# A change to a kernel

A Trainium2 kernel in raw Bass. Each change is traced through the code before it is run; then its result is given, and at the end why.

## The inputs

From the reference program:

~~~python
kernel_name = 'mk_perceiver_d1_seqx_r4_1c950a'
~~~

The reference program's inputs, by name, type and shape:

~~~text
x: float32 [64, 64, 256]
ctx_1024: float32 [64, 256, 256]
L0_xattn_Wq: float32 [256, 256]
L0_xattn_bq: float32 [256]
L0_xattn_Wkv: float32 [512, 256]
L0_xattn_bkv: float32 [512]
L0_xattn_q_gamma: float32 [16]
L0_xattn_q_beta: float32 [16]
L0_xattn_k_gamma: float32 [16]
L0_xattn_k_beta: float32 [16]
L0_xattn_Wproj: float32 [256, 256]
L0_xattn_bproj: float32 [256]
L0_attn_Wq: float32 [256, 256]
L0_attn_bq: float32 [256]
L0_attn_Wk: float32 [256, 256]
L0_attn_bk: float32 [256]
L0_attn_Wv: float32 [256, 256]
L0_attn_bv: float32 [256]
L0_attn_Wo: float32 [256, 256]
L0_attn_bo: float32 [256]
L0_attn_J_attn: float32 [16, 16, 16]
L0_attn_lambda_attn: float32 []
L0_ffn_router_w: float32 [256, 16]
L0_ffn_gate_w: float32 [16, 256, 128]
L0_ffn_up_w: float32 [16, 256, 128]
L0_ffn_down_w: float32 [16, 128, 256]
L0_ffn_shared_gate_w: float32 [256, 256]
L0_ffn_shared_up_w: float32 [256, 256]
L0_ffn_shared_down_w: float32 [256, 256]
~~~

## The kernel

This version passes the check below. Parts that the changes do not touch are left out, as marked.

~~~python
from contextlib import ExitStack
import numpy as np
import concourse.bass as bass
from concourse import mybir
ALU = mybir.AluOpType
ACT = mybir.ActivationFunctionType
AX = mybir.AxisListType
F32 = mybir.dt.float32
BF16 = mybir.dt.bfloat16
F32R = mybir.dt.float32r
I32 = mybir.dt.int32
U32 = mybir.dt.uint32
P = 128
DIM = 256
H, HD = 16, 16
B, N, M = 64, 64, 256
TOK = B * N
TILES = TOK // P
KD = DIM // P
HG = P // HD
G = H // HG
QG = 4
HP = H // 2
E, F = 16, 128
PAIRS = 2 * TOK
SLOTS = PAIRS // P + E
DEEP = 4
EPS = 1e-5
MASKED = -1e30
MAGIC = 1597463007.0
C_XT, C_Q = 1, 2
C_K, C_V = (0, 3), (4, 5)
C_USES, C_BANKS = 6, 2
A_QT, A_KT = 0, (1, 2)
A_MAX = 3
A_S = 11
A_OT = 19
A_USES, A_BANKS = 20, 2
B_XT, B_QK, B_V, B_QJ = 0, 1, 2, 3
B_S, B_PT, B_O = (4, 5), (6, 7), (8, 9)
B_WO, B_HT, B_GU, B_ST, B_Y = 10, 11, 12, 13, 14
B_USES, B_BANKS = 15, 3
class Event:
    def __init__(self, sem, k=1, per=1):
        self.sem, self.k, self.per = sem, k, per
    def of(self, tile):
        return tile * self.per + self.k
def freed(eng, event, tile, buffers=1):
    if not isinstance(tile, int) or tile >= buffers:
        eng.wait_ge(event.sem, tile * event.per + (event.k - buffers * event.per))
def ahead(eng, event, j, lag):
    if not isinstance(j, int) or j >= lag:
        eng.wait_ge(event.sem, event.of(j - lag))
def column(t, j):
    return t[:, j:j + 1] if isinstance(j, int) else t[:, bass.ds(j, 1)]
def row(t, j):
    return t[:, j, :] if isinstance(j, int) else t[:, bass.ds(j, 1), :].rearrange("p o m -> p (o m)")
def block_of(t, j):
    return t[j] if isinstance(j, int) else t[bass.ds(j, 1), :, :].rearrange("o p m -> p (o m)")
def perceiver_block(nc, w, out):
    x, ctxT = w["x"], w["ctxT"]
    with ExitStack() as ctx:
        def sb(name, shape, dt=F32):
            return ctx.enter_context(nc.sbuf_tensor(name, shape, dt))
        def sem(name):
            return ctx.enter_context(nc.semaphore(name))
# ... lines 67 to 70 left out
        wa = {n: sb("wa_" + n, [P, KD, DIM]) for n in "qkvo"}
        jmix = sb("jmix", [P, QG, P])
        w_route = sb("w_route", [P, KD, E])
        ws_gu = sb("ws_gu", [P, KD, 2 * DIM])
        ws_down = sb("ws_down", [P, KD, DIM])
        cols = sb("cols", [P, 15])
# ... lines 77 to 83 left out
        before = sb("before", [P, P])
# ... lines 85 to 125 left out
        x1T = sb("x1T", [P, KD, P])
# ... lines 127 to 178 left out
        rows_d = nc.dram_tensor("normalised_rows", (TOK, DIM), F32, kind="Internal").ap()
        base_d = nc.dram_tensor("rows_without_experts", (TOK, DIM), F32, kind="Internal").ap()
        y_d = nc.dram_tensor("expert_rows", (SLOTS * P, DIM), F32, kind="Internal").ap()
        ringC = ctx.enter_context(nc.psum_tensor("ringC", [P, C_BANKS, 512], F32))
        ringA = ctx.enter_context(nc.psum_tensor("ringA", [P, A_BANKS, 512], F32))
        oA = ctx.enter_context(nc.psum_tensor("oA", [P, 512], F32))
        ringB = ctx.enter_context(nc.psum_tensor("ringB", [P, B_BANKS, 512], F32))
        def bankA(u):
            return ringA[:, u % A_BANKS, :]
        def bankC(u):
            return ringC[:, u % C_BANKS, :]
        def bankB(u):
            return ringB[:, u % B_BANKS, :]
        def ring(name, banks, uses):
            full = [sem(f"full{name}{k}") for k in range(banks)]
            free = [sem(f"free{name}{k}") for k in range(banks)]
            return ([Event(full[u % banks], u // banks + 1, uses // banks) for u in range(uses)],
                    [Event(free[u % banks], u // banks + 1, uses // banks) for u in range(uses)])
        fullC, freeC = ring("C", C_BANKS, C_USES)
        fullA, freeA = ring("A", A_BANKS, A_USES)
        fullB, freeB = ring("B", B_BANKS, B_USES)
        def claim(pe, free, banks, u, tile):
            if u >= banks:
                pe.wait_ge(free[u - banks].sem, free[u - banks].of(tile))
            else:
                freed(pe, free[u + len(free) - banks], tile)
        def claimA(pe, u, tile):
            claim(pe, freeA, A_BANKS, u, tile)
        def claimC(pe, u, tile):
            claim(pe, freeC, C_BANKS, u, tile)
        def claimB(pe, u, tile):
            claim(pe, freeB, B_BANKS, u, tile)
        x1_ready, x2_ready, su_ready, qkT_ready = freeA[A_OT], freeB[B_WO], freeB[B_GU], freeB[B_QK]
# ... lines 212 to 229 left out
        def chain(name, *steps):
            one = sem(name)
            return {n: Event(one, k + 1, len(steps)) for k, n in enumerate(steps)}
# ... lines 233 to 253 left out
        def bank(k):
            return ringC[:, k, :] if k < 2 else ringA[:, k - 2, :] if k < 4 else oA[:, :] if k == 4 else ringB[:, k - 5, :]
        block = ctx.enter_context(nc.Block())
        def rounds(eng, count, body, drain=0):
            for c in range(DEEP):
                body(c, c, 0)
            with eng.Fori(1, count // DEEP) as n:
                for c in range(DEEP):
                    body(n * DEEP + c, c, n)
            for c in range(drain):
                body(count + c, c, count // DEEP)
        def tiles(eng, step):
            for e in range(5):
                step(*(e - lag if e >= lag else None for lag in range(5)), (e - 1) % 2)
            with eng.Fori(2, TILES // 2 - 1) as n:
                for odd in range(2):
                    step(*(n * 2 + (odd + 1 - lag) for lag in range(5)), odd)
            for e in range(TILES - 1, TILES + 4):
                step(*(e - lag if e - lag < TILES else None for lag in range(5)), (e - 1) % 2)
# ... lines 273 to 275 left out
        def _(sp):
            def load(dst, src, done=weights_in):
                sp.dma_start(dst, src).then_inc(done, 16)
            def halves(name):
                return w[name].rearrange("(k p) n -> p k n", p=P)
            def load_cross_weights():
                load(cols[:, :], w["cols"])
                load(rows[:, :, :], w["rows"].partition_broadcast(P))
                load(wx_kv_in, halves("wx_kv"))
                load(wx_q[:, :, :], halves("wx_q"))
                load(wx_o[:, :, :], w["wx_o"])
                load(wa["o"][:, :, :], halves("wa_o"))
                load(ident[:, :], w["ident"])
                load(headmask[:, :], w["headmask"])
            def load_self_weights():
                for dst, name in ((wa["q"], "wa_q"), (wa["k"], "wa_k"), (wa["v"], "wa_v"), (w_route, "w_route"),
                                  (ws_down, "ws_down")):
                    load(dst[:, :, :], halves(name), self_weights_in)
                load(ws_gu[:, :, 0:DIM], halves("ws_gate"), self_weights_in)
                load(ws_gu[:, :, DIM:2 * DIM], halves("ws_up"), self_weights_in)
                load(jmix[:, :, :], w["jmix"], self_weights_in)
                load(quadmask[:, :], w["quadmask"], self_weights_in)
                load(causal[:, :], w["causal"], self_weights_in)
            def load_expert_weights():
                load(before[:, :], w["before"], expert_weights_in)
                load(numbers[:, :], w["numbers"].partition_broadcast(P), expert_weights_in)
                load(lane_no[:, :], w["lane_no"], expert_weights_in)
                load(w_down[:, :, :], w["e_down"].rearrange("e f d -> f e d"), expert_weights_in)
                for k in range(KD):
                    for half, name in enumerate(("e_gate", "e_up")):
                        load(w_gu[:, k, :, half * F:(half + 1) * F], w[name][:, k * P:(k + 1) * P, :].rearrange("e p f -> p e f"),
                             expert_weights_in)
            def load_tile(c):
                freed(sp, ev["ct_rest_ready"], c)
                for k in range(KD):
                    here = ctx_d[c, k] if isinstance(c, int) else \
                        ctx_d[bass.ds(c, 1), k, :, :, :].rearrange("o p b m -> p (o b) m")
                    sp.dma_start(ct_in[:, k, :, :], here).then_inc(ctx_in[k], 16)
                freed(sp, ev["xn_ready"], c)
                freed(sp, ev["xres_ready"], c)
                sp.dma_start(xt[:, :], block_of(x_d, c)).then_inc(x_in, 16)
            def step(e, c, a, b, d, s):
                if e is not None:
                    load_tile(e)
                if isinstance(e, int) and e == 0:
                    load_self_weights()
                if isinstance(e, int) and e == 2:
                    load_expert_weights()
                if d is not None:
                    sp.wait_ge(ev["h_ready"].sem, ev["h_ready"].of(d))
                    sp.dma_start(block_of(rows_t, d), h[:, :]).then_inc(h_out, 16)
                    sp.wait_ge(freeB[B_Y].sem, freeB[B_Y].of(d))
                    sp.dma_start(block_of(base_t, d), base[:, :]).then_inc(base_out, 16)
            rows_t = rows_d.rearrange("(t p) d -> t p d", p=P)
# ... lines 330 to 334 left out
            def store_y(j, c, n):
                sp.wait_ge(ev["y_ready"].sem, ev["y_ready"].of(j))
                sp.dma_start(block_of(y_t, j), y[:, c, :]).then_inc(y_out[c], 16)
            rounds(sp, SLOTS, store_y)
            def store_out(t, c, n):
                ahead(sp, ev["half_summed"], t, DEEP)
                sp.dma_start(base4[:, c, :], block_of(base_t, t)).then_inc(base_in[c], 16)
                if not isinstance(t, int) or t >= 2:
                    store_last(t - 2, (c - 2) % DEEP, n)
            def store_last(t, c, n):
                sp.wait_ge(ev["res_ready"].sem, ev["res_ready"].of(t))
                sp.dma_start(block_of(out_t, t), res[:, c, :]).then_inc(out_done[c], 16)
# ... lines 347 to 353 left out
        def _(pe):
            pe.wait_ge(setup_dve, 1)
            for side, wo in ((0, wx_o), (1, wa["o"])):
                for k in range(2):
                    mm = pe.matmul(ringA[:, side, 0:DIM], bcol[:, 2 * side + k, :], wo[:, k, :], start=(k == 0), stop=(k == 1))
            mm.then_inc(setup_pe, 1)
            pe.wait_ge(weights_set, 1)
            def context_product(c, s, u, jj, part, halves=(0, 1)):
                if 0 in halves:
                    claimC(pe, u, c)
                if u == C_K[0] and 0 in halves:
                    pe.wait_ge(ev["ct_rest_ready"].sem, ev["ct_rest_ready"].of(c))
                for half in halves:
                    j = 2 * jj + half
                    for k in range(KD):
                        for n, (left, right) in enumerate(((ct, wx_kv), (ct, wx_kv_rest), (ct_rest, wx_kv))):
                            mm = pe.matmul(bankC(u)[:, half * DIM:(half + 1) * DIM],
                                           left[:, s, k, j // 2, (j % 2) * P:(j % 2 + 1) * P],
                                           right[:, k, part * DIM:(part + 1) * DIM],
                                           start=(k == 0 and n == 0), stop=(k == 1 and n == 2))
                if 1 in halves:
                    mm.then_inc(fullC[u].sem, 1)
            def turn(claim_, u, bank, full, src, tile):
                claim_(pe, u, tile)
                for k in range(KD):
                    mm = pe.transpose(bank(u)[:, k * P:(k + 1) * P], src[:, k * P:(k + 1) * P], ident[:, :])
                mm.then_inc(full[u].sem, 1)
            def project(claim_, u, bank, full, lhs, rhs, tile, n=DIM):
                claim_(pe, u, tile)
                for k in range(KD):
                    mm = pe.matmul(bank(u)[:, 0:n], lhs(k), rhs[:, k, 0:n], start=(k == 0), stop=(k == 1))
                mm.then_inc(full[u].sem, 1)
            def keys_turned(a, g):
                claimA(pe, A_KT[g], a)
                if g == 0:
                    pe.wait_ge(ev["kn23_ready"].sem, ev["kn23_ready"].of(a))
                for j in range(4):
                    mm = pe.transpose(bankA(A_KT[g])[:, j * P:(j + 1) * P], kn[:, j, g * P:(g + 1) * P], ident[:, :])
                mm.then_inc(fullA[A_KT[g]].sem, 1)
            def rough_scores(a, rounds_):
                for r in rounds_:
                    b, g, half = r // 4, r // 2 % 2, r % 2
                    u = A_MAX + r
                    claimA(pe, u, a)
                    if r == 0:
                        pe.wait_ge(freeA[A_KT[1]].sem, freeA[A_KT[1]].of(a))
                    if r in (0, 2):
                        pe.wait_ge(ev[f"qbdb{g}_ready"].sem, ev[f"qbdb{g}_ready"].of(a))
                    for c in range(2):
                        hh = 4 * half + 2 * c
                        mm = pe.matmul(bankA(u)[:, c * M:(c + 1) * M], qbdb[:, g, b, hh:hh + 2, :].rearrange("p a n -> p (a n)"),
                                       kTb[:, g, b * M:(b + 1) * M], start=True, stop=True)
                    mm.then_inc(fullA[u].sem, 1)
            def scores(a, r):
                b, g, mc = r // 4, r // 2 % 2, r % 2
                u = A_S + r
                claimA(pe, u, a)
                pe.matmul(bankA(u), kT[:, g, b * M + mc * P:b * M + (mc + 1) * P],
                          qbd[:, g, b, :, :].rearrange("p a n -> p (a n)"), start=True, stop=False)
                pe.wait_ge(ev[f"shift{b}_ready"].sem, ev[f"shift{b}_ready"].of(a))
                pe.matmul(bankA(u), negones[:, :], shift[:, b, 4 * g:4 * g + 4, :].rearrange("p a n -> p (a n)"),
                          start=False, stop=True).then_inc(fullA[u].sem, 1)
            def weighted(a, q):
                b, g = q // 2, q % 2
                pe.wait_ge(freeA[A_S + 2 * q + 1].sem, freeA[A_S + 2 * q + 1].of(a))
                if q == 0:
                    freed(pe, ev["on1_ready"], a)
                if q == 2:
                    pe.wait_ge(ev["on0_ready"].sem, ev["on0_ready"].of(a))
                for p4 in range(4):
                    hp = 4 * g + p4
                    for mc in range(2):
                        mm = pe.matmul(oA[:, hp * 34:hp * 34 + 33], pt[:, q % 2, mc, p4 * P:(p4 + 1) * P],
                                       va[:, 2 * b + mc, hp, 0:33], start=(mc == 0), stop=(mc == 1))
                mm.then_inc(ev[f"pv{q}"].sem, 1)
            def heads_turned(a):
                claimA(pe, A_OT, a)
                for b in range(2):
                    pe.wait_ge(ev[f"on{b}_ready"].sem, ev[f"on{b}_ready"].of(a))
                    mm = pe.transpose(bankA(A_OT)[:, b * P:(b + 1) * P], on[:, b, :, :].rearrange("p a d -> p (a d)"), ident[:, :])
                mm.then_inc(fullA[A_OT].sem, 1)
            def self_qk(b):
                if isinstance(b, int) and b == 0:
                    pe.wait_ge(self_weights_in, 16 * 10)
                claimB(pe, B_QK, b)
                pe.wait_ge(freeB[B_XT].sem, freeB[B_XT].of(b))
                for s, wt in enumerate((wa["q"], wa["k"])):
                    for g in range(G):
                        at = (s * G + g) * P
                        for k in range(KD):
                            mm = pe.matmul(bankB(B_QK)[:, at:at + P], wt[:, k, g * P:(g + 1) * P], x1T[:, k, :],
                                           start=(k == 0), stop=(k == 1))
                mm.then_inc(fullB[B_QK].sem, 1)
            def self_mix(b):
                if isinstance(b, int) and b == 0:
                    pe.wait_ge(self_weights_set, 1)
                claimB(pe, B_QJ, b)
                pe.wait_ge(ev["q4_ready"].sem, ev["q4_ready"].of(b))
                for q4 in range(QG):
                    mm = pe.matmul(bankB(B_QJ)[:, q4 * P:(q4 + 1) * P], jmix[:, q4, :], qk4[:, 0, q4, :], start=True, stop=True)
                mm.then_inc(fullB[B_QJ].sem, 1)
            def self_scores(b, g):
                claimB(pe, B_S[g], b)
                pe.wait_ge(bdt_ready.sem, bdt_ready.of(b))
                pe.wait_ge(qkT_ready.sem, qkT_ready.of(b))
                for p4 in range(4):
                    q4, j = 2 * g + p4 // 2, p4 % 2
                    for bb in range(2):
                        at = (p4 * 2 + bb) * N
                        mm = pe.matmul(bankB(B_S[g])[:, at:at + N],
                                       bd[:, q4, bb, 2 * j:2 * j + 2, :].rearrange("p a n -> p (a n)"),
                                       qk4[:, 1, q4, bb * N:(bb + 1) * N], start=True, stop=True)
                mm.then_inc(fullB[B_S[g]].sem, 1)
            def probs_turned(b, g):
                claimB(pe, B_PT[g], b)
                pe.wait_ge(ev["pn_ready"].sem, ev["pn_ready"].of(b))
                for p4 in range(4):
                    hp = 4 * g + p4
                    mm = pe.transpose(bankB(B_PT[g])[:, p4 * P:(p4 + 1) * P],
                                      pn[:, 2 * hp:2 * hp + 2, :].rearrange("p a n -> p (a n)"), ident[:, :])
                mm.then_inc(fullB[B_PT[g]].sem, 1)
            def self_weighted(b, bb):
                claimB(pe, B_O[bb], b)
                if bb == 0:
                    pe.wait_ge(freeB[B_V].sem, freeB[B_V].of(b))
                    pe.wait_ge(freeB[B_PT[1]].sem, freeB[B_PT[1]].of(b))
                pe.matmul(bankB(B_O[bb])[0:32, 0:HD], v2[:, 0, 0, :], v2[:, 0, 0, 0:HD], start=True, stop=True)
                lo = bb * N
                for g in range(G):
                    for odd in range(2):
                        for p4 in range(4):
                            hp = 4 * g + p4
                            mm = pe.matmul(bankB(B_O[bb])[32 * p4:32 * p4 + 32, g * N:(g + 1) * N],
                                           v2[lo:lo + N, hp, odd, :], pT[lo:lo + N, hp, odd * N:(odd + 1) * N],
                                           start=(odd == 0), stop=(odd == 1))
                mm.then_inc(fullB[B_O[bb]].sem, 1)
            def step(e, c, a, b, d, s):
                if c is not None:
                    context_product(c, s, C_K[0], 0, 0, (0,))
                if d is not None:
                    pe.wait_ge(su_ready.sem, su_ready.of(d))
                    turn(claimB, B_ST, bankB, fullB, su, d)
                if c is not None:
                    context_product(c, s, C_K[0], 0, 0, (1,))
                if d is not None:
                    pe.wait_ge(freeB[B_ST].sem, freeB[B_ST].of(d))
                    project(claimB, B_Y, bankB, fullB, lambda k: suT[:, k, :], ws_down, d)
                if b is not None:
                    pe.wait_ge(ev["x1n_ready"].sem, ev["x1n_ready"].of(b))
                    turn(claimB, B_XT, bankB, fullB, x1n, b)
                if a is not None:
                    rough_scores(a, (0, 1))
                if b is not None:
                    self_qk(b)
                if c is not None:
                    pe.wait_ge(ev["xn_ready"].sem, ev["xn_ready"].of(c))
                    turn(claimC, C_XT, bankC, fullC, xn, c)
                if a is not None:
                    rough_scores(a, (2, 3))
                if b is not None:
                    project(claimB, B_V, bankB, fullB, lambda k: x1T[:, k, :], wa["v"], b)
                if a is not None:
                    rough_scores(a, (4,))
                if c is not None:
                    pe.wait_ge(freeC[C_XT].sem, freeC[C_XT].of(c))
                    project(claimC, C_Q, bankC, fullC, lambda k: xnT[:, k, :], wx_q, c)
                if a is not None:
                    rough_scores(a, (5,))
                    rough_scores(a, (6, 7))
                if b is not None:
                    self_mix(b)
                if a is not None:
                    for r in range(4):
                        scores(a, r)
                    weighted(a, 0)
                if b is not None:
                    self_scores(b, 0)
                    self_scores(b, 1)
                if a is not None:
                    weighted(a, 1)
                    scores(a, 4)
                    scores(a, 5)
                if c is not None:
                    context_product(c, s, C_K[1], 1, 0)
                if a is not None:
                    weighted(a, 2)
                    scores(a, 6)
                    scores(a, 7)
                if b is not None:
                    probs_turned(b, 0)
                    probs_turned(b, 1)
# ... lines 545 to 553 left out
                if b is not None:
                    pe.wait_ge(o2T_ready.sem, o2T_ready.of(b))
                    project(claimB, B_WO, bankB, fullB, lambda k: o2T[:, k, :, :].rearrange("p a n -> p (a n)"), wa["o"], b)
                if c is not None:
                    context_product(c, s, C_V[1], 1, 1)
# ... lines 559 to 567 left out
                if b is not None:
                    pe.wait_ge(ev["h_ready"].sem, ev["h_ready"].of(b))
                    turn(claimB, B_HT, bankB, fullB, h, b)
                if c is not None:
                    keys_turned(c, 0)
                if b is not None:
                    pe.wait_ge(ev["hT_ready"].sem, ev["hT_ready"].of(b))
                    for k in range(KD):
                        mm = pe.matmul(bankB(B_HT)[:, DIM:DIM + E], hT[:, k, :], w_route[:, k, :], start=(k == 0), stop=(k == 1))
                    mm.then_inc(ev["route_full"].sem, 1)
                    project(claimB, B_GU, bankB, fullB, lambda k: hT[:, k, :], ws_gu, b, 2 * DIM)
                if c is not None:
                    keys_turned(c, 1)
# ... lines 581 to 590 left out
            def place(t, c, n):
                for k in range(2):
                    q = 2 * (c % 2) + k
                    if k == 0:
                        pe.wait_ge(ev["hot_ready"].sem, ev["hot_ready"].of(t))
                    mm = pe.matmul(bank(2)[:, 0:2 * SLOTS], at_slot[:, q, :], at_column[:, q, :], start=False, stop=False,
                                   skip_group_check=True)
                mm.then_inc(ev["hot_used"].sem, 1)
# ... lines 599 to 601 left out
            def expert(j, c, n):
                if not isinstance(j, int) or j < SLOTS:
                    pe.reg_load(lies_at[c], column(weights_at_i[0:1, :], j))
                def now(lag):
                    i = j - lag
                    return not isinstance(i, int) or 0 <= i < SLOTS, i, (c - lag) % DEEP
# ... lines 608 to 615 left out
                if go:
                    col = pe.snap(lies_at[s], min_val=0, max_val=(E - 1) * DIM)
                    pe.wait_ge(ev["rowsT_ready"].sem, ev["rowsT_ready"].of(i))
                    ahead(pe, ev["esu_ready"], i, 2)
                    for k in range(KD):
                        mm = pe.matmul(bank(2 + s % 2)[:, 0:2 * F], xgT[:, s % 2, k * P:(k + 1) * P],
                                       w_gu[:, k, :, :].rearrange("p e f -> p (e f)")[:, bass.ds(col, 2 * F)],
# ... lines 623 to 641 left out
        def _(act):
            act.wait_ge(weights_set, 1)
            def values(c, jj):
                u = C_V[jj]
                act.wait_ge(fullC[u].sem, fullC[u].of(c))
                if jj == 0:
                    freed(act, ev["pv3"], c)
                act.activation(va[:, 2 * jj:2 * jj + 2, :, 0:32],
                               bankC(u).rearrange("p (j h d) -> p j h d", j=2, d=32), ACT.Copy).then_inc(freeC[u].sem, 1)
            def squares(c, jj):
                u = C_K[jj]
                act.wait_ge(freeC[u].sem, freeC[u].of(c))
                freed(act, ev[("k_sum01", "k_sum23")[jj]], c)
                act.activation(ksq[:, 2 * jj:2 * jj + 2, :], kc[:, 2 * jj:2 * jj + 2, :], ACT.Square)\
                    .then_inc(ev[("k_sq01", "k_sq23")[jj]].sem, 1)
            def exponential(a, r):
                act.wait_ge(fullA[A_S + r].sem, fullA[A_S + r].of(a))
                q = r // 2
                if r % 2 == 0:
                    if q >= 2:
                        act.wait_ge(ev[f"pv{q - 2}"].sem, ev[f"pv{q - 2}"].of(a))
                    else:
                        freed(act, ev[f"pv{q + 2}"], a)
                act.activation(pt[:, q % 2, r % 2, :], bankA(A_S + r), ACT.Exp).then_inc(freeA[A_S + r].sem, 1)
            def rows_of(dst, bank_, full, done, b):
                act.wait_ge(full.sem, full.of(b))
                act.copy(dst[:, :, :].rearrange("p k n -> p (k n)"), bank_[:, 0:DIM]).then_inc(done.sem, 1)
            def keys_in(c, g):
                act.wait_ge(fullA[A_KT[g]].sem, fullA[A_KT[g]].of(c))
                if g == 0:
                    freed(act, fullA[A_S + 7], c)
                act.activation(kT[:, g, :], bankA(A_KT[g]), ACT.Identity, bias=cols[:, 3:4], scale=cols[:, 2:3])
                act.activation(kTb[:, g, :], bankA(A_KT[g]), ACT.Identity, bias=cols[:, 3:4], scale=cols[:, 2:3])\
                    .then_inc(freeA[A_KT[g]].sem, 1)
            def queries_or_keys(b, side, done):
                act.wait_ge(fullB[B_QK].sem, fullB[B_QK].of(b))
                freed(act, fullB[B_S[1]], b)
                for q4 in range(QG):
                    g, lo = q4 // 2, q4 % 2 * (P // 2)
                    raw = bankB(B_QK)[lo:lo + P // 2, (side * G + g) * P:(side * G + g + 1) * P]
                    bias = cols[lo:lo + P // 2, 4 + 2 * side + g:5 + 2 * side + g]
                    quarter = cols[lo:lo + P // 2, 13 + g:14 + g]
                    act.activation(qk4[P // 2:P, side, q4, :], raw, ACT.Tanh, bias=bias)
                    ins = act.activation(qk4[0:P // 2, side, q4, :], raw, ACT.Identity,
                                         bias=bias if side else quarter, scale=1.0 if side else HD ** -0.5)
                ins.then_inc(done.sem, 1)
            def rough_queries(a, g):
                act.wait_ge(ev[f"qbd{g}_ready"].sem, ev[f"qbd{g}_ready"].of(a))
                act.copy(qbdb[:, g, :, :, :], qbd[:, g, :, :, :]).then_inc(ev[f"qbdb{g}_ready"].sem, 1)
            def step(e, c, a, b, d, s):
                if d is not None:
                    freed(act, fullB[B_Y], d)
                    rows_of(suT, bankB(B_ST), fullB[B_ST], freeB[B_ST], d)
                if b is not None:
                    freed(act, fullB[B_V], b)
                    rows_of(x1T, bankB(B_XT), fullB[B_XT], freeB[B_XT], b)
                if a is not None:
                    rough_queries(a, 1)
                if b is not None:
                    queries_or_keys(b, 0, ev["q4_ready"])
                if c is not None:
                    freed(act, fullC[C_Q], c)
                    rows_of(xnT, bankC(C_XT), fullC[C_XT], freeC[C_XT], c)
                if b is not None:
                    queries_or_keys(b, 1, qkT_ready)
                if c is not None:
                    squares(c, 0)
                if b is not None:
                    act.wait_ge(fullB[B_V].sem, fullB[B_V].of(b))
                    freed(act, fullB[B_O[1]], b)
                    vv = bankB(B_V)[:, 0:DIM].rearrange("p (h o d) -> p h o d", o=2, d=HD)
                    act.activation(v2[:, :, 0, 0:HD], vv[:, :, 0, :], ACT.Copy)
                    act.activation(v2[:, :, 1, HD:2 * HD], vv[:, :, 1, :], ACT.Copy).then_inc(freeB[B_V].sem, 1)
                if c is not None:
                    act.wait_ge(freeC[C_Q].sem, freeC[C_Q].of(c))
# ... lines 717 to 730 left out
                if b is not None:
                    for g in range(G):
                        act.wait_ge(fullB[B_PT[g]].sem, fullB[B_PT[g]].of(b))
                        if g == 0:
                            freed(act, fullB[B_O[1]], b)
                        act.copy(pT[:, 4 * g:4 * g + 4, :].rearrange("p a n -> p (a n)"), bankB(B_PT[g])).then_inc(freeB[B_PT[g]].sem, 1)
                if b is not None:
                    freed(act, fullB[B_WO], b)
                    for bb in range(2):
                        act.wait_ge(fullB[B_O[bb]].sem, fullB[B_O[bb]].of(b))
                        act.activation(o2T[:, :, bb, :], bankB(B_O[bb])[:, 0:P].rearrange("p (g n) -> p g n", g=G), ACT.Copy)\
                            .then_inc(freeB[B_O[bb]].sem, 1)
                if c is not None:
                    values(c, 0)
# ... lines 745 to 750 left out
                if c is not None:
                    values(c, 1)
                if c is not None:
                    act.wait_ge(fullA[A_QT].sem, fullA[A_QT].of(c))
                    freed(act, ev["qbd1_ready"], c)
                    act.activation(qT[:, :, :].rearrange("p k n -> p (k n)"), bankA(A_QT)[:, 0:DIM], ACT.Identity,
                                   bias=cols[:, 1:2], scale=cols[:, 0:1]).then_inc(freeA[A_QT].sem, 1)
                if b is not None:
                    freed(act, fullB[B_GU], b)
                    rows_of(hT, bankB(B_HT), fullB[B_HT], ev["hT_ready"], b)
                if c is not None:
                    keys_in(c, 0)
                if b is not None:
                    act.wait_ge(fullB[B_GU].sem, fullB[B_GU].of(b))
                    freed(act, ev["sg_ready"], b)
                    act.activation(th[:, :], bankB(B_GU)[:, 0:DIM], ACT.Tanh, scale=0.5).then_inc(ev["th_ready"].sem, 1)
                if c is not None:
                    keys_in(c, 1)
                    rough_queries(c, 0)
            tiles(act, step)
            act.wait_ge(routed, 2)
            act.activation(prob, tmp, ACT.Exp).then_inc(exps_ready, 1)
            act.wait_ge(ids_ready, 1)
            def expert(j, c, n):
                def now(lag):
                    i = j - lag
                    return not isinstance(i, int) or 0 <= i < SLOTS, i, (c - lag) % DEEP
                go, i, s = now(0)
                if go:
                    act.wait_ge(ev["rows_turned"].sem, ev["rows_turned"].of(i))
                    ahead(act, ev["gu_ready"], i, 2)
                    act.copy(xgT[:, s % 2, :], bank(s % 2)[:, 0:DIM]).then_inc(ev["rowsT_ready"].sem, 1)
                go, i, s = now(1)
                if go:
                    act.wait_ge(ev["gu_ready"].sem, ev["gu_ready"].of(i))
                    ahead(act, ev["esg_ready"], i, 2)
                    act.activation(eth[:, s % 2, :], bank(2 + s % 2)[:, 0:F], ACT.Tanh, scale=0.5).then_inc(ev["eth_ready"].sem, 1)
# ... lines 788 to 794 left out
        def _(pool):
# ... lines 796 to 843 left out
            def gather(j, c, n):
                if not (isinstance(n, int) and n == 0):
                    pool.wait_ge(rows_in[c], 16 * n)
                pool.tensor_copy(now_ids[:, c:c + 1], column(ids, j)).then_inc(ev["ids_copied"].sem, 1)
                pool.wait_ge(ev["ids_copied"].sem, ev["ids_copied"].of(j))
                ahead(pool, ev["rows_turned"], j, DEEP)
                pool.tensor_tensor(idle[:, :], lane_no[:, :], lane_no[:, :], ALU.add)
                pool.indirect_dma_start(out=xg[:, c, :], out_offset=None, in_=rows_d[:, :],
                                        in_offset=bass.IndirectOffsetOnAxis(ap=now_ids[:, c:c + 1], axis=0)).then_inc(rows_in[c], 16)
# ... lines 853 to 870 left out
        def _(dve):
# ... lines 872 to 876 left out
            dve.wait_ge(weights_in, 16 * 8)
            dve.tensor_copy(bcol, cols[:, 9:13].unsqueeze(2).to_broadcast([P, 4, P])).then_inc(setup_dve, 1)
            dve.tensor_reduce(wmean[:, :, 0:H], wx_q[:, :, :].rearrange("p k (h d) -> p k h d", d=HD), AX.X, ALU.add)
            dve.tensor_reduce(wmean[:, :, H:2 * H], wx_kv_in[:, :, 0:DIM].rearrange("p k (h d) -> p k h d", d=HD), AX.X, ALU.add)
# ... lines 881 to 899 left out
            def normalise(t, ln, src, dst, pre, done):
                dve.bn_stats(ln[:, 0:6], src[:, :]).then_inc(ev[pre + "_stats"].sem, 1)
                dve.wait_ge(ev[pre + "_stats"].sem, ev[pre + "_stats"].of(t))
                dve.memset(ln[:, 15:16], 0.0)
                dve.bn_aggr(ln[:, 6:8], ln[:, 0:6]).then_inc(ev[pre + "_meanvar"].sem, 1)
                dve.wait_ge(ev[pre + "_meanvar"].sem, ev[pre + "_meanvar"].of(t))
                dve.tensor_scalar(ln[:, 8:9], ln[:, 7:8], EPS, None, ALU.add).then_inc(ev[pre + "_veps"].sem, 1)
            def normalised(t, ln, src, dst, pre, done):
                dve.wait_ge(ev[pre + "_rstd"].sem, ev[pre + "_rstd"].of(t))
                dve.tensor_scalar(dst[:, :], src[:, :], ln[:, 6:7], ln[:, 9:10], ALU.subtract, ALU.mult).then_inc(ev[done].sem, 1)
            def keys(a, jj):
                u = C_K[jj]
                dve.wait_ge(fullC[u].sem, fullC[u].of(a))
                if jj == 0:
                    freed(dve, ev["kn23_ready"], a)
                dve.tensor_tensor(kc[:, 2 * jj:2 * jj + 2, :], bankC(u).rearrange("p (j n) -> p j n", j=2),
                                  rows[:, 1, :].unsqueeze(1).to_broadcast([P, 2, DIM]), ALU.add).then_inc(freeC[u].sem, 1)
            def sums(a, jj):
                dve.wait_ge(ev[("k_sq01", "k_sq23")[jj]].sem, ev[("k_sq01", "k_sq23")[jj]].of(a))
                dve.tensor_reduce(ss[:, H * (1 + 2 * jj):H * (3 + 2 * jj)],
                                  ksq[:, 2 * jj:2 * jj + 2, :].rearrange("p j (h d) -> p (j h) d", d=HD), AX.X, ALU.add)\
                    .then_inc(ev[("k_sum01", "k_sum23")[jj]].sem, 1)
# ... lines 922 to 940 left out
            def blocks(dst, src, mask):
                shape = [P, 2, mask.shape[1], N]
                return dict(out=dst, in0=src.unsqueeze(2).to_broadcast(shape),
                            in1=mask[:, :].unsqueeze(1).unsqueeze(3).to_broadcast(shape), op=ALU.mult)
            def query_blocks(c, g):
                dve.tensor_tensor(**blocks(qbd[:, g, :, :, :], qT[:, g, :].rearrange("p (b n) -> p b n", b=2), headmask))\
                    .then_inc(ev[f"qbd{g}_ready"].sem, 1)
            def maxima(a, rounds_):
                for r in rounds_:
                    bb, u = r // 4, A_MAX + r
                    dve.wait_ge(fullA[u].sem, fullA[u].of(a))
                    if r % 4 == 0:
                        freed(dve, ev[f"shift{bb}_ready"], a)
                    dve.tensor_reduce(mx[:, bb, 2 * (r % 4):2 * (r % 4) + 2], bankA(u).rearrange("p (c m) -> p c m", c=2),
                                      AX.X, ALU.max).then_inc(freeA[u].sem, 1)
            def heads_out(a, bb):
                oo = oA[:, 0:HP * 34].rearrange("p (a e) -> p a e", e=34)
                dve.wait_ge(ev[f"pv{2 * bb + 1}"].sem, ev[f"pv{2 * bb + 1}"].of(a))
                dve.reciprocal(rz[:, bb, :], oo[:, :, 32]).then_inc(ev[f"rz{bb}"].sem, 1)
                dve.wait_ge(ev[f"rz{bb}"].sem, ev[f"rz{bb}"].of(a))
                freed(dve, fullA[A_OT], a)
                for odd in range(2):
                    lo = odd * N
                    dve.tensor_tensor(on[lo:lo + N, bb, :, :], oo[lo:lo + N, :, odd * HD:(odd + 1) * HD],
                                      rz[lo:lo + N, bb, :].unsqueeze(2).to_broadcast([N, HP, HD]), ALU.mult)\
                        .then_inc(ev[(f"onlo{bb}", f"on{bb}_ready")[odd]].sem, 1)
            def step(e, c, a, b, d, s):
                if d is not None:
                    dve.wait_ge(fullB[B_Y].sem, fullB[B_Y].of(d))
                    if not isinstance(d, int) or d > 0:
                        dve.wait_ge(base_out, 16 * d)
                    dve.tensor_tensor(base[:, :], bankB(B_Y)[:, 0:DIM], x2[:, :], ALU.add).then_inc(freeB[B_Y].sem, 1)
                if c is not None:
                    dve.wait_ge(x_in, c * 16 + 16)
                    normalise(c, lnA, xt, xn, "a", "xn_ready")
                    keys(c, 0)
                    freed(dve, fullC[C_XT], c)
                    normalised(c, lnA, xt, xn, "a", "xn_ready")
                if a is not None:
                    maxima(a, (0, 1))
                    maxima(a, (2, 3, 4))
                if c is not None:
                    dve.wait_ge(fullC[C_Q].sem, fullC[C_Q].of(c))
                    dve.tensor_tensor(qc[:, :], bankC(C_Q)[:, 0:DIM], rows[:, 0, :], ALU.add).then_inc(freeC[C_Q].sem, 1)
                if a is not None:
                    maxima(a, (5, 6, 7))
                if b is not None:
                    if isinstance(b, int) and b == 0:
                        dve.wait_ge(self_weights_in, 16 * 10)
                        dve.tensor_scalar(jmix[P // 2:P, :, :], jmix[P // 2:P, :, :], cols[P // 2:P, 8:9], None, ALU.mult)
                        dve.tensor_scalar(ws_down[:, :, :], ws_down[:, :, :], 0.5, None, ALU.mult).then_inc(self_weights_set, 1)
                    dve.wait_ge(fullB[B_QJ].sem, fullB[B_QJ].of(b))
                    freed(dve, fullB[B_S[1]], b)
                    for q4 in range(QG):
                        ins = dve.tensor_tensor(**blocks(bd[:, q4, :, :, :], bankB(B_QJ)[:, q4 * P:(q4 + 1) * P]
                                                         .rearrange("p (b n) -> p b n", b=2), quadmask))
                    ins.then_inc(bdt_ready.sem, 1)
                if e is not None:
                    for k in range(KD):
                        dve.wait_ge(ctx_in[k], e * 16 + 16)
                    freed(dve, fullC[C_V[1]], e, buffers=2)
                    dve.tensor_copy(ct[:, 1 - s, :, :, :], ct_in[:, :, :, :]).then_inc(ev["ct_ready"].sem, 1)
                if c is not None:
                    dve.wait_ge(ev["q_sq"].sem, ev["q_sq"].of(c))
                    dve.tensor_reduce(ss[:, 0:H], qsq[:, :].rearrange("p (h d) -> p h d", d=HD), AX.X, ALU.add).then_inc(ev["q_sum"].sem, 1)
                if b is not None:
                    for g in range(G):
                        dve.wait_ge(fullB[B_S[g]].sem, fullB[B_S[g]].of(b))
                        if g == 0:
                            freed(dve, ev["sh_ready"], b)
                        dve.scalar_tensor_tensor(sc[:, 8 * g:8 * g + 8, :], bankB(B_S[g]).rearrange("p (a n) -> p a n", n=N), 1.0,
                                                 causal[:, :].unsqueeze(1).to_broadcast([P, 8, N]), ALU.mult, ALU.add)\
                            .then_inc(freeB[B_S[g]].sem, 1)
                    for g in range(G):
                        dve.wait_ge(freeB[B_S[g]].sem, freeB[B_S[g]].of(b))
                    dve.tensor_reduce(mx2[:, :], sc[:, :, :], AX.X, ALU.max).then_inc(ev["mx2_ready"].sem, 1)
                if a is not None:
# ... lines 1018 to 1036 left out
                if b is not None:
                    dve.wait_ge(fullB[B_WO].sem, fullB[B_WO].of(b))
                    dve.wait_ge(ev["x1b_ready"].sem, ev["x1b_ready"].of(b))
                    freed(dve, freeB[B_Y], b)
                    dve.tensor_tensor(x2[:, :], bankB(B_WO)[:, 0:DIM], x1b[:, :], ALU.add).then_inc(x2_ready.sem, 1)
                    dve.wait_ge(x2_ready.sem, x2_ready.of(b))
                    normalise(b, lnC, x2, h, "c", "h_ready")
                if b is not None:
                    freed(dve, fullB[B_HT], b)
                    if not isinstance(b, int) or b > 0:
                        dve.wait_ge(h_out, 16 * b)
                    normalised(b, lnC, x2, h, "c", "h_ready")
# ... lines 1049 to 1056 left out
                if a is not None:
                    freed(dve, fullB[B_XT], a)
                    normalised(a, lnB, x1, x1n, "b", "x1n_ready")
                if b is not None:
                    dve.wait_ge(ev["route_full"].sem, ev["route_full"].of(b))
                    dve.tensor_copy(row(logits, b), bankB(B_HT)[:, DIM:DIM + E]).then_inc(freeB[B_HT].sem, 1)
                if c is not None:
                    dve.wait_ge(freeA[A_QT].sem, freeA[A_QT].of(c))
# ... lines 1065 to 1067 left out
                if b is not None:
                    dve.wait_ge(ev["th_ready"].sem, ev["th_ready"].of(b))
                    dve.scalar_tensor_tensor(sg[:, :], th[:, :], 1.0, bankB(B_GU)[:, 0:DIM], ALU.add, ALU.mult).then_inc(ev["sg_ready"].sem, 1)
                    dve.wait_ge(ev["sg_ready"].sem, ev["sg_ready"].of(b))
                    freed(dve, fullB[B_ST], b)
                    dve.tensor_tensor(su[:, :], sg[:, :], bankB(B_GU)[:, DIM:2 * DIM], ALU.mult).then_inc(su_ready.sem, 1)
                if c is not None:
                    query_blocks(c, 1)
# ... lines 1076 to 1079 left out
            def link(ins):
                steps[0] += 1
                ins.then_inc(routed, 1)
                dve.wait_ge(routed, steps[0])
            def te(v):
                return v.rearrange("p (t e) -> p t e", e=E)
            def by_tile(v):
                return v.unsqueeze(2).to_broadcast([P, TILES, E])
# ... lines 1088 to 1145 left out
            def hots(t, c, n):
                if not isinstance(t, int) or t >= 2:
                    dve.wait_ge(ev["hot_used"].sem, ev["hot_used"].of(t - 2))
                for k in range(2):
                    q = 2 * (c % 2) + k
                    dve.tensor_scalar(at_slot[:, q, :], lane, column(in_tile[:, k, :], t), None, ALU.is_equal)
                    dve.tensor_scalar(at_column[:, q, 0:SLOTS], slot_tile, column(of_tile[:, k, :], t), lane_no[:, :],
                                      ALU.is_equal, ALU.mult)
                    ins = dve.tensor_scalar(at_column[:, q, SLOTS:2 * SLOTS], slot_tile, column(of_tile[:, k, :], t),
                                            column(tile_no, t), ALU.is_equal, ALU.mult)
                ins.then_inc(ev["hot_ready"].sem, 1)
# ... lines 1157 to 1162 left out
                def now(lag):
                    i = j - lag
                    return not isinstance(i, int) or 0 <= i < SLOTS, i, (c - lag) % DEEP
# ... lines 1166 to 1182 left out
            def combine(t, c, n):
                dve.wait_ge(base_in[c], 16 * n + 16)
                dve.wait_ge(yg_in[c], 32 * n + 32)
                if not (isinstance(n, int) and n == 0):
                    dve.wait_ge(out_done[c], 16 * n)
                dve.scalar_tensor_tensor(res[:, c, :], yg[:, c, 0, :], column(coef[:, 0, :], t), base4[:, c, :], ALU.mult, ALU.add)\
                    .then_inc(ev["half_summed"].sem, 1)
                dve.wait_ge(ev["half_summed"].sem, ev["half_summed"].of(t))
                dve.scalar_tensor_tensor(res[:, c, :], yg[:, c, 1, :], column(coef[:, 1, :], t), res[:, c, :], ALU.mult, ALU.add)\
                    .then_inc(ev["res_ready"].sem, 1)
            rounds(dve, TILES, combine)
def laid_out(a):
    def t(m):
        return np.ascontiguousarray(m.T)
    def col(v):
        return v.reshape(-1, P).T
    def per_head(v):
        return np.tile(v, HG).reshape(P, 1)
# ... lines 1201 to 1203 left out
    jmix = np.zeros((QG, 2, H // QG, HD, 2, H // QG, HD), f32)
# ... lines 1205 to 1208 left out
    d = {
# ... lines 1210 to 1216 left out
        "cols": np.ascontiguousarray(np.concatenate(
            [per_head(a["L0_xattn_q_gamma"]), per_head(a["L0_xattn_q_beta"]),
             per_head(a["L0_xattn_k_gamma"]), per_head(a["L0_xattn_k_beta"]),
             col(a["L0_attn_bq"]), col(a["L0_attn_bk"]), np.tile(a["L0_attn_lambda_attn"].reshape(1, 1), (P, 1)),
# ... lines 1221 to 1230 left out
        "causal": np.tile(np.where(q[None] > q[:, None], MASKED, 0).astype(f32), (2, 1)),
    }
    return {n: np.ascontiguousarray(v) for n, v in d.items()}
def kernel(**inputs):
    import numpy as _np
    import concourse.bacc as _bacc
    from concourse import mybir as _mybir
    from concourse.bass_utils import run_bass_kernel_spmd as _run
    nc = _bacc.Bacc("TRN2", target_bir_lowering=False, num_devices=1)
    arrays = laid_out({n: _np.asarray(a) for n, a in inputs.items()})
    aps = {n: nc.dram_tensor(f"in_{n}", a.shape, _mybir.dt.from_np(a.dtype), kind="ExternalInput").ap() for n, a in arrays.items()}
    out = nc.dram_tensor("out", (TOK, DIM), F32, kind="ExternalOutput").ap()
    perceiver_block(nc, aps, out)
    r = _run(nc, [{f"in_{n}": a for n, a in arrays.items()}], core_ids=[0])
    return r.results[0]["out"].reshape(B, N, DIM)
~~~

## The check

Each version is built for the chip and then run in the instruction-level simulator with its race detector on. The run must end, and the outputs must be finite and agree with the reference within bounds. A version can fail by a data race, a semaphore race, a deadlock, NaN or inf, wrong values, a read of memory that it has not written, or a refusal by the build. The simulator fills memory that was never written with NaN and refuses most reads of bytes that still belong to an earlier tile.

## Change 1, to the kernel above

~~~diff
--- before.py
+++ after.py
@@ -432,18 +432,19 @@
                     pe.wait_ge(ev[f"on{b}_ready"].sem, ev[f"on{b}_ready"].of(a))
                     mm = pe.transpose(bankA(A_OT)[:, b * P:(b + 1) * P], on[:, b, :, :].rearrange("p a d -> p (a d)"), ident[:, :])
                 mm.then_inc(fullA[A_OT].sem, 1)
-            def self_qk(b):
-                if isinstance(b, int) and b == 0:
-                    pe.wait_ge(self_weights_in, 16 * 10)
-                claimB(pe, B_QK, b)
-                pe.wait_ge(freeB[B_XT].sem, freeB[B_XT].of(b))
-                for s, wt in enumerate((wa["q"], wa["k"])):
-                    for g in range(G):
-                        at = (s * G + g) * P
-                        for k in range(KD):
-                            mm = pe.matmul(bankB(B_QK)[:, at:at + P], wt[:, k, g * P:(g + 1) * P], x1T[:, k, :],
-                                           start=(k == 0), stop=(k == 1))
-                mm.then_inc(fullB[B_QK].sem, 1)
+            def self_qk(b, side):
+                if side == 0:
+                    if isinstance(b, int) and b == 0:
+                        pe.wait_ge(self_weights_in, 16 * 10)
+                    claimB(pe, B_QK, b)
+                    pe.wait_ge(freeB[B_XT].sem, freeB[B_XT].of(b))
+                for g in range(G):
+                    at = (side * G + g) * P
+                    for k in range(KD):
+                        mm = pe.matmul(bankB(B_QK)[:, at:at + P], wa["qk"[side]][:, k, g * P:(g + 1) * P], x1T[:, k, :],
+                                       start=(k == 0), stop=(k == 1))
+                if side == 1:
+                    mm.then_inc(fullB[B_QK].sem, 1)
             def self_mix(b):
                 if isinstance(b, int) and b == 0:
                     pe.wait_ge(self_weights_set, 1)
@@ -502,14 +503,18 @@
                     pe.wait_ge(ev["x1n_ready"].sem, ev["x1n_ready"].of(b))
                     turn(claimB, B_XT, bankB, fullB, x1n, b)
                 if a is not None:
-                    rough_scores(a, (0, 1))
-                if b is not None:
-                    self_qk(b)
+                    rough_scores(a, (0, 1,))
+                if b is not None:
+                    self_qk(b, 0)
+                if a is not None:
+                    rough_scores(a, (2,))
+                if b is not None:
+                    self_qk(b, 1)
                 if c is not None:
                     pe.wait_ge(ev["xn_ready"].sem, ev["xn_ready"].of(c))
                     turn(claimC, C_XT, bankC, fullC, xn, c)
                 if a is not None:
-                    rough_scores(a, (2, 3))
+                    rough_scores(a, (3,))
                 if b is not None:
                     project(claimB, B_V, bankB, fullB, lambda k: x1T[:, k, :], wa["v"], b)
                 if a is not None:
@@ -518,11 +523,11 @@
                     pe.wait_ge(freeC[C_XT].sem, freeC[C_XT].of(c))
                     project(claimC, C_Q, bankC, fullC, lambda k: xnT[:, k, :], wx_q, c)
                 if a is not None:
-                    rough_scores(a, (5,))
-                    rough_scores(a, (6, 7))
+                    rough_scores(a, (5, 6,))
                 if b is not None:
                     self_mix(b)
                 if a is not None:
+                    rough_scores(a, (7,))
                     for r in range(4):
                         scores(a, r)
                     weighted(a, 0)
@@ -692,6 +697,8 @@
                 if d is not None:
                     freed(act, fullB[B_Y], d)
                     rows_of(suT, bankB(B_ST), fullB[B_ST], freeB[B_ST], d)
+                if a is not None:
+                    rough_queries(a, 0)
                 if b is not None:
                     freed(act, fullB[B_V], b)
                     rows_of(x1T, bankB(B_XT), fullB[B_XT], freeB[B_XT], b)
@@ -766,7 +773,6 @@
                     act.activation(th[:, :], bankB(B_GU)[:, 0:DIM], ACT.Tanh, scale=0.5).then_inc(ev["th_ready"].sem, 1)
                 if c is not None:
                     keys_in(c, 1)
-                    rough_queries(c, 0)
             tiles(act, step)
             act.wait_ge(routed, 2)
             act.activation(prob, tmp, ACT.Exp).then_inc(exps_ready, 1)
~~~

### Trace

1. Hunks in order.
 - `self_qk(b, side)`: one function becomes two calls. Side 0 holds the waits and `claimB(pe, B_QK, b)`; side 1 holds the increment of `fullB[B_QK]`. Touches ringB bank 1 (use 1), `x1T`, `wa["q"]`, `wa["k"]`.
 - PE step, top: order is now rough 0, 1; self_qk side 0; rough 2; self_qk side 1; turn of `xn`; rough 3. Touches ringA uses 3 to 6.
 - PE step, middle: rough 5, 6; then `self_mix(b)`; then rough 7; then the scores. Touches ringA uses 8 to 10, ringB use 3 and `self_weights_set`.
 - ACT step, top: `rough_queries(a, 0)` is added after the `suT` copy. Touches `qbd`, `qbdb`, `qbd0_ready`, `qbdb0_ready`.
 - ACT step, end: `rough_queries(c, 0)` is removed.

2. Tile indices. `tiles` calls `step(*(e - lag if e >= lag else None for lag in range(5)), ...)`, so e, c, a, b, d are lags 0 to 4. At e=2: c=1, a=0, b=None. At e=3: c=2, a=1, b=0, d=None. At e=4: a=2, b=1, d=0. The prologue uses Python ints, so the `b == 0` branches occur at e=3.

3. Hunk 1: does splitting `self_qk` spoil the PSUM groups? Side 0 writes columns 0:128 and 128:256 of the bank, side 1 writes 256:384 and 384:512. Each g closes its k=0, k=1 pair before the next start. The Trainium skill's PSUM page says a `first_mm` clears bits and not data, so completed columns keep their sums. Rough 2 in between is use 5, ringA bank 5 % 2 = 1, a different tensor. ACT reads only after `fullB[B_QK]`, incremented on side 1's last matmul. TensorE matmuls complete in program order, by its page, so that one increment covers both sides. Sound.

4. Hunk 2: can rough 2 between the sides stall the PE for ever? Rough 2 runs `claimA(pe, 5, a)`, a wait on `freeA[3]`, and `qbdb1_ready`.
 - `freeA[3]` comes from DVE `maxima(a, (0, 1))`, which needs uses 3 and 4, both issued before side 0. Before that, DVE waits on `fullB[B_Y]` of d and `fullC[C_K[0]]`, issued earlier by PE, and on the previous tile's `fullC[C_XT]`.
 - `qbdb1_ready` comes from ACT `rough_queries(a, 1)`, which follows the `x1T` copy (needing `fullB[B_XT]`, already issued) and precedes `queries_or_keys(b, 0, ...)`, the first to need `fullB[B_QK]`.
 No cycle here. Rough 3 after the `xn` turn waits on `freeA[4]`, from the same `maxima` call, so that position is harmless too.

5. Hunks 4 and 5: does the moved `rough_queries` still write the right tile before it is read? The old call ran on c at the end of a step; the new one runs on a in the next step, the same tile. Tile 0: old e=1, new e=2. The last tile, TILES-1 = 31: new call at e=33, where a=31 is not None. Each tile gets exactly one increment of `qbdb0_ready`. PE's first reader is r=0, waiting `ev["qbdb0_ready"].of(a)`.

6. Does the new ACT position block it? At e=4, ACT first waits `fullB[B_ST]` of d=0; PE issues that turn before rough 0. `qbd0_ready` of a was produced by DVE in the previous step. Overwriting `qbdb[:, 0]` while tile a-1 is still read: ACT waits for `qbd0_ready(a)`, and DVE reaches that query block only after its earlier `maxima` for tile a-1, which waited for the matmuls that read `qbdb`. The reverse, `qbd[:, 0]` being overwritten in the same step, also lies after DVE's `maxima` waits, hence after `qbdb0_ready(a)`. Ordered.

7. Hunk 3, the moved rough 7. Who sets what `self_mix` waits for? In `self_mix`, at b == 0, PE executes `pe.wait_ge(self_weights_set, 1)`. The printed increment is on DVE: `dve.tensor_scalar(ws_down[:, :, :], ..., 0.5, None, ALU.mult).then_inc(self_weights_set, 1)`. It sits inside the `b == 0` branch, directly after
 `if a is not None: maxima(a, (5, 6, 7))`.
 Does that `maxima` need something PE now issues after `self_mix`? For r=7, u = 3 + 7 = 10, and DVE executes `dve.wait_ge(fullA[10].sem, fullA[10].of(a))`. The increment of use 10 is at the end of rough 7, which now follows `self_mix(b)`.

8. With numbers at e=3, a=1, b=0. Ring A has 20 uses over 2 banks, so per = 10. Use 10 is on bank 0 with k = 10 // 2 + 1 = 6, and `of(1)` = 16. Increments on bank 0 so far: tile 0 gives 10; tile 1 gives uses 0, 2, 4, 6, 8, which is 5. Total 15. Rough 5 (use 8) needs 15 and passes; rough 7 needs 16.
 - PE: rough 5 and 6 issued, then `self_mix(0)` stops at `self_weights_set >= 1`, value 0.
 - DVE: finishes r=5 and r=6, stops at bank 0's full semaphore >= 16, value 15.
 PE cannot reach use 10, and DVE cannot reach the `self_weights_set` increment. Both streams are in order.

9. Could another source break the ring? The remaining bank 0 increments belong to PE instructions behind the stop: rough 7, the scores, and tile 2's `A_QT` use. `self_weights_set` has one printed increment, after `self_weights_in` reaches 160. The gaps in the listing might mention the semaphore again, but the printed increment marks the end of the scaling of `jmix` and `ws_down`, so an earlier one would defeat its purpose. In the old order rough 7 preceded `self_mix`, which let DVE past r=7 first.

10. Later trips, such as b=1, lack the `self_weights_set` wait. There `self_mix` needs only `freeB[B_XT]` and `q4_ready`, both from ACT without help from r=7, so the steady state would not stall. Only the first trip with b=0 closes the cycle, and the run must pass through it.

11. Weighing. The split projection, rough 2 and the moved query copy are ordered. The move of rough 7 behind `self_mix` makes a two-engine cycle at e=3 that no schedule avoids, and no earlier fault was found in steps e=0 to 2. The forecast is a hang: PE waiting for `self_weights_set`, DVE waiting for ringA use 10.

Verdict before the run: it deadlocks (chance of passing: 2 in 100).

### Result

The version deadlocked.

~~~text
DeadlockException: Deadlock detected!
simulate(): machine quiescent with 12 timeline(s) still parked — deadlock:
  Core 0: DVE waits for PE, PE waits for DVE.
  The program has branches, so an instruction said to be still to come may never run.
  Core 0: DVE is stuck at I-5038 (TensorReduce, kernel.py:960): fullA0 (Sem104) is 15 and must be >= 16. PE I-671 (Matmult, kernel.py:404) would add 1, but comes 6 instructions after I-664, where PE is stuck; 64 more instructions would add to it.
  Core 0: PE is stuck at I-664 (EventSemaphore, just before kernel.py:454): self_weights_set (Sem118) is 0 and must be >= 1. DVE I-5041 (TensorScalarPtr, kernel.py:997) would add 1, but comes 2 instructions after I-5038, where DVE is stuck.
  Core 0: PL is stuck at I-4292 (EventSemaphore, just before kernel.py:817): freeA0 (Sem106) is 15 and must be >= 16. ACT I-3327 (Activation, kernel.py:670) wo
~~~

## Trying a fix

Steps 7 and 8 found this: PE at `self_weights_set` 0, needing 1; DVE at `fullA0` 15, needing 16. The repair must signal the scaling independently of rough 7. Moving DVE's `b == 0` block above `maxima(a, (5, 6, 7))` does so and keeps the new PE order.

~~~diff
--- before.py
+++ after.py
@@ -989,11 +989,11 @@
                     dve.wait_ge(fullC[C_Q].sem, fullC[C_Q].of(c))
                     dve.tensor_tensor(qc[:, :], bankC(C_Q)[:, 0:DIM], rows[:, 0, :], ALU.add).then_inc(freeC[C_Q].sem, 1)
+                if isinstance(b, int) and b == 0:
+                    dve.wait_ge(self_weights_in, 16 * 10)
+                    dve.tensor_scalar(jmix[P // 2:P, :, :], jmix[P // 2:P, :, :], cols[P // 2:P, 8:9], None, ALU.mult)
+                    dve.tensor_scalar(ws_down[:, :, :], ws_down[:, :, :], 0.5, None, ALU.mult).then_inc(self_weights_set, 1)
                 if a is not None:
                     maxima(a, (5, 6, 7))
                 if b is not None:
-                    if isinstance(b, int) and b == 0:
-                        dve.wait_ge(self_weights_in, 16 * 10)
-                        dve.tensor_scalar(jmix[P // 2:P, :, :], jmix[P // 2:P, :, :], cols[P // 2:P, 8:9], None, ALU.mult)
-                        dve.tensor_scalar(ws_down[:, :, :], ws_down[:, :, :], 0.5, None, ALU.mult).then_inc(self_weights_set, 1)
                     dve.wait_ge(fullB[B_QJ].sem, fullB[B_QJ].of(b))
                     freed(dve, fullB[B_S[1]], b)
~~~

DVE now raises `self_weights_set` before any wait on rough 7, so `self_mix(0)` proceeds and PE issues use 10. The added early wait, 160 on `self_weights_in`, is one that PE already passed in `self_qk` side 0 and depends only on loads. Both scalings still precede their PE readers, and the counts are unchanged. The remaining risk is a later trip, where rough 2 between the projection sides may meet a dependency in the left-out Pool code. Chance of passing: 90 in 100.

The patched version passed the check.

The run confirms that the deadlock is gone; it does not test any hunk alone, and the patched version was not run on a chip. The patch cures the fault and keeps the whole change. It gives up only the first trip's order: DVE scales before the step's last `maxima`. By the printed code the block could also stand earlier in that step. "before any wait on rough 7" is false: tile 0's was passed at e=2. "The repair must signal the scaling independently of rough 7" is too strong: putting rough 7 back before `self_mix(b)` would also break the cycle, but it would take back that part of the change.

## Why change 1 failed

The rule comes from the code: PE and DVE each run in order, so a wait on one engine must not stand ahead of work that the other needs before it can make the awaited increment. In the kernel before the change, `rough_scores(a, (6, 7))` came before `self_mix(b)`, which protected the same `b == 0` wait.

A chip would hang too (not run), since the Trainium skill's debugging page lists unsatisfiable semaphore waits as a cause of hangs.

The trace in hindsight. The verdict was right. Step 7 decided it by asking who sets `self_weights_set` and what DVE must pass first; step 8's count holds.

Step 9 is false in its list: "The remaining bank 0 increments belong to PE instructions behind the stop: rough 7, the scores, and tile 2's `A_QT` use". Use 2, `A_KT[1]`, is on bank 0 as well, and later tiles add more. All still come after the stop, so the conclusion holds.

Step 4's list of DVE waits is short: the printed code also has DVE wait for `base_out`, `x_in`, its own `a_stats` and `a_meanvar`, and the previous tile's `kn23_ready` and `shift0_ready`, and `normalised` waits for `a_rstd`, whose increment is not printed. Step 6 rests on left-out lines: `query_blocks(c, 0)` is not printed. Step 8's count rests on the unprinted `A_QT` issue of tiles 0 and 1, which the value 15 in the message settles. The failing run settles step 9's doubt about another increment of `self_weights_set`: none had come. The moved query copy stands in the patched version, which passed.

To carry over. When work on one engine is moved behind a wait, including a first-trip-only one, find the increment on the other engine and list every wait ahead of it there; if one of them needs the moved work, the two engines deadlock.
